# Two-layer graph network: edge mean aggregation, attention softmax, residual normalisation

A Trainium2 kernel in Tile, and a series of changes to it. Each change is traced through the code, then its result is given.

Phase `p0` loads indices and weights, transposes index rows on TensorE, projects the nodes, gathers the first `RAW` source groups into `ring`, and computes `flag`, a run-time value that tells whether the windowed path `near()` or the general path `far()` applies. `near()` makes two passes over `GN` = 196 groups of 512 edges: `e0` sums messages per window of 96 nodes into `sum_t`, and `e1` does the attention softmax per macro of up to 12 groups and sums into `out_t`. Each pass is a software pipeline written out step by step under `tc.manual_schedule()`, with node blocks of 128 rows handled at steps derived from `FINAL`. Tile inserts the semaphores between TensorE, VectorE, ScalarE, gpsimd gathers and SP DMAs, and a tag's buffers bound how far one queue runs ahead of another. A last phase normalises over all nodes and writes the output.

## The inputs

The reference program's inputs, by name, type and shape:

~~~text
x: float32 [6250, 128]
src: int32 [100000]
dst: int32 [100000]
edge_attr_64: float32 [100000, 64]
L0_gnn_W_edge: float32 [64, 128]
L0_gnn_W_ne: float32 [256, 128]
L0_gnn_b_ne: float32 [128]
L0_gnn_W_self: float32 [128, 128]
L0_gnn_b_self: float32 [128]
L1_gnn_w_l: float32 [128, 128]
L1_gnn_b_l: float32 [128]
L1_gnn_w_r: float32 [128, 128]
L1_gnn_b_r: float32 [128]
L1_gnn_att: float32 [4, 32]
L1_gnn_bias: float32 [128]
L1_gnn_ln_w: float32 [128]
L1_gnn_ln_b: float32 [128]
~~~

## The kernel

This version passes the check below. Parts that the changes do not touch are left out, as marked.

~~~python
import itertools
from contextlib import ExitStack
import concourse.bass as bass
import concourse.tile as tile
from concourse import mybir
from concourse.masks import make_identity
from concourse._compat import with_exitstack
F32 = mybir.dt.float32
F32R = mybir.dt.float32r
I32 = mybir.dt.int32
AF = mybir.ActivationFunctionType
OP = mybir.AluOpType
AX = mybir.AxisListType
SP = mybir.EngineType.SP
P = 128
N = 6250
E = 100000
D = 128
DE = 64
H, C = 4, 32
SLOPE = 0.2
EPS = 1e-5
NB = -(-N // P)
NP = NB * P
TAIL = N - (NB - 1) * P
BG = 7
NG = NB // BG
G = 4
CH = 16
T = 784
NR = NP + P
HW = C + 1
BIG = 1e30
W = 96
GN = T // G
S = G * P
LAG = 2
def least(g):
    return N * (max(g - LAG, 0) / GN) ** 2
FINAL = [next((c for c in range(GN - 1) if least(c + 1) - 1 >= (b + 1) * P), GN - 1) for b in range(NB)]
TV = -(-E // P)
NOWHERE = 1e6
RAW = 15
MACROS = (12,) * 15 + (9, 7)
AHEAD = 4
BUFS = 30
MG = max(MACROS)
HV = C + 2
CR, CC = 125, 800
TR = 112
LAST = E - (P - 1) * T
K0 = G
K1 = 3 * G
RA, RB = 2, 4
W0 = D + 1
WX = D
WM = WX + H
W1 = WM + H * HW
@with_exitstack
def gnn_resnorm(
    ctx: ExitStack,
    tc: tile.TileContext,
    x, src, dst, ea, w_edge, w_ne, b_ne, w_self, b_self,
    w_l, b_l, w_r, b_r, att, bias, ln_w, ln_b, out,
):
    nc = tc.nc
    PSUM = bass.MemoryType.PSUM
    const = ctx.enter_context(tc.tile_pool(name="const", bufs=1))
    dram = ctx.enter_context(tc.tile_pool(name="dram", bufs=1, space=bass.MemoryType.DRAM))
    xw_t = dram.tile([NP, D], F32, name="xw_t")
    xl_t = dram.tile([NP, D], F32, name="xl_t")
    def blocks(t, c0, c1, g):
        return t[g * BG * P:(g + 1) * BG * P, c0:c1].rearrange("(b p) d -> p b d", p=P)
    const_t = {}
    def keep(name, *shape, dtype=F32):
        const_t[name] = const.tile(list(shape), dtype, name=name)
        return const_t[name]
    ident, ones, valid = keep("ident", P, P), keep("ones", P, P), keep("valid", P, 1)
    wc, w_xs, b_xs = keep("wc", P, 2 * D), keep("w_xs", P, 2 * D), keep("b_xs", P, 2 * D)
    w_lr, b_lr = keep("w_lr", P, 2 * D), keep("b_lr", P, 2 * D)
    att_b, bias_b, lnw_b, lnb_b = (keep(f"row_{n}", P, D) for n in ("att", "bias", "ln_w", "ln_b"))
    flag = keep("flag", 1, 1, dtype=I32)
    fst = keep("fst", 1, GN, dtype=I32)
    fst_f = keep("fst_f", 1, GN)
    dpad = dram.tile([1, E + 2 * S], F32, name="dpad")
    src_i = keep("src_i", P, T, dtype=I32)
    dl = keep("dl", P, T)
    nb = keep("nb", P, GN)
    sel = keep("sel", P, GN)
    iota_w, iota_p = keep("iota_w", P, W), keep("iota_p", P, 1)
    lself = keep("lself", P, NB, H)
    x1 = keep("x1", P, NB, D)
    xl = keep("xl", P, NB, D)
    stat = keep("stat", P, NB, nc.vector.BN_AGGR_DIM)
    ring = keep("ring", P, BUFS, G, D)
    def over(t, n):
        return t.unsqueeze(1).to_broadcast([t.shape[0], n, t.shape[1]])
    def spread(t, n):
        return t.unsqueeze(2).to_broadcast([t.shape[0], t.shape[1], n])
    def moments(pool, y):
        n = y.shape[1]
        st = pool.tile([P, n, nc.vector.BN_STATS_DIM], F32, name=f"ln_st{n}")
        mv = pool.tile([P, n, nc.vector.BN_AGGR_DIM], F32, name=f"ln_mv{n}")
# ... lines 104 to 106 left out
        rs = pool.tile([P, n], F32, name=f"ln_rs{n}")
# ... lines 108 to 110 left out
    def normed(pool, y, z, mv, rs, act=False):
        n = y.shape[1]
        nc.vector.reciprocal(rs, rs)
        if act:
            nm = pool.tile([P, n], F32, name=f"ln_nm{n}")
# ... lines 116 to 122 left out
    def first_nodes(pool, bank, lag):
        XB = {}
        def load(g):
            xb = XB[g] = pool.tile([P, BG, D], F32, name="xb", bufs=3)
# ... lines 127 to 140 left out
        for b in range(NB + lag):
            yield
            if b < NB:
# ... lines 144 to 146 left out
                xT = turned[b] = pool.tile([P, D], F32, name="nT", bufs=4)
# ... lines 148 to 152 left out
            if i == 0:
                xw[g] = pool.tile([P, BG, D], F32, name="xw", bufs=2)
# ... lines 155 to 164 left out
    def first_output(pool, b0, s):
        n = s.shape[1]
        bs = slice(b0, b0 + n)
        rc = pool.tile([P, n], F32, name=f"rc{n}")
        nc.vector.tensor_scalar(rc, s[:, :, D], 1.0, None, op0=OP.max)
        nc.vector.reciprocal(rc, rc)
        y = pool.tile([P, n, D], F32, name=f"y{n}")
        nc.vector.tensor_tensor(y, s[:, :, 0:D], spread(rc, D), op=OP.mult)
        nc.vector.tensor_add(y, y, x1[:, bs, :])
        return y, *moments(pool, y)
    def turn(b, bank):
        nc.tensor.transpose(bank[:, 2 * D:3 * D], x1[:, b, :], ident)
    def times_lr(pool, bank):
        xT = pool.tile([P, D], F32, name="xT")
        nc.scalar.copy(xT, bank[:, 2 * D:3 * D])
        nc.tensor.matmul(bank[:, 0:2 * D], xT, w_lr, start=True, stop=True)
    def second_input(pool, banks, b0, r):
# ... lines 182 to 185 left out
        for b in range(n):
            nc.vector.tensor_add(r[:, b, 0:D], banks[b][:, D:2 * D], b_lr[:, D:])
        y = pool.tile([P, n, D], F32, name=f"y{n}")
# ... lines 189 to 192 left out
    def ready(pool, b0, n, lnw_r=lnw_b):
        bs = slice(b0, b0 + n)
        st = pool.tile([P, n, nc.vector.BN_STATS_DIM], F32, name=f"rd_st{n}")
        for b in range(n):
            nc.vector.bn_stats(st[:, b, :], xl[:, b0 + b, :])
            nc.vector.bn_aggr(stat[:, b0 + b, :], st[:, b, :])
        nc.vector.tensor_tensor(xl[:, bs, :], xl[:, bs, :], over(lnw_r, n), op=OP.mult)
    def gather(to, table, index, t):
        nc.gpsimd.indirect_dma_start(
            out=to, out_offset=None, in_=table[0:min(table.shape[0], NP), :],
            in_offset=bass.IndirectOffsetOnAxis(ap=index[:, t:t + 1], axis=0))
    def tiles_of(g):
        return range(g * G, min((g + 1) * G, TV))
    XG = {}
    slots = itertools.cycle(range(BUFS))
    def gather_group(g, table):
        XG[g] = ring[:, next(slots)]
        if len(tiles_of(g)) < G:
            nc.vector.memset(XG[g], 0.0)
        for t in tiles_of(g):
            gather(XG[g][:, t - g * G, :], table, src_i, t)
    with tc.tile_pool(name="p0", bufs=1) as pool, tc.tile_pool(name="p0p", bufs=1, space=PSUM) as ps, \
            tc.manual_schedule():
        LR = T // TR - 1
        FULL = E // P
        def rows_of(name, ap, pad):
            rows = pool.tile([TR, LR + 1, P], I32, name=name)
            nc.vector.memset(rows[:, LR, :], pad)
            o = LR * TR
            nc.sync.dma_start(rows[:, 0:LR, :], ap[0:o * P].rearrange("(c r p) -> r c p", r=TR, p=P))
            nc.sync.dma_start(rows[0:FULL - o, LR, :], ap[o * P:FULL * P].rearrange("(r p) -> r p", p=P))
            return rows
        def spare_row(rows, ap):
            r = FULL - LR * TR
            nc.sync.dma_start(rows[r:r + 1, LR, 0:E - FULL * P], ap[FULL * P:E].rearrange("(r p) -> r p", r=1))
        def turned(rows, name):
            rf = pool.tile([TR, LR + 1, P], F32, name=name)
            for c in range(LR + 1):
                nc.vector.tensor_copy(rf[:, c, :], rows[:, c, :])
                pt = ps.tile([P, TR], F32, name="pt", bufs=2)
                nc.tensor.transpose(pt, rf[:, c, :], ident[0:TR, 0:TR])
                yield c, pt
        def on_each(t, ap):
            nc.sync.dma_start(t, bass.AP(tensor=ap.tensor, offset=ap.offset, ap=[[0, P], [1, D]]))
        nodes = first_nodes(pool, lambda: ps.tile([P, 4 * D], F32, name="bank", bufs=4), 2)
        make_identity(nc, ident)
        s_rows = rows_of("s_rows", src, 0)
        nc.scalar.dma_start(fst, bass.AP(tensor=dst.tensor, offset=dst.offset, ap=[[S, 1], [S, GN], [1, 1]]))
        nc.scalar.dma_start(w_xs[:, 0:D], w_ne[0:D, :])
        nc.scalar.dma_start(w_xs[:, D:], w_self)
        d = pool.tile([CR, CC + 1], I32, name="d")
        nc.vector.memset(d[:, CC:], 2 * N)
        nc.sync.dma_start(d[0:CR - 1], bass.AP(tensor=dst.tensor, offset=dst.offset, ap=[[CC, CR - 1], [1, CC + 1]]))
        nc.sync.dma_start(d[CR - 1:CR, 0:CC], dst[E - CC:E].rearrange("(p t) -> p t", p=1))
        next(nodes)
# ... lines 248 to 250 left out
        lim = pool.tile([1, GN], F32, name="lim")
        for t, step, base, p in ((lim, GN, -LAG, 0), (iota_w, W, 0, 0), (iota_p, 1, 0, 1)):
            nc.gpsimd.iota(t, pattern=[[1, step]], base=base, channel_multiplier=p, allow_small_or_imprecise_dtypes=True)
        spare_row(s_rows, src)
        for k, v in enumerate((b_ne, b_self)):
            on_each(b_xs[:, k * D:(k + 1) * D], v)
        next(nodes)
        we2 = pool.tile([P, D], F32, name="we2")
        wn2 = pool.tile([P, D], F32, name="wn2")
        nc.sync.dma_start(we2[0:DE], w_edge)
        nc.sync.dma_start(we2[DE:], w_edge)
        nc.sync.dma_start(wn2, w_ne[D:, :])
        next(nodes)
        d_rows = rows_of("d_rows", dst, int(NOWHERE))
        spare_row(d_rows, dst)
        nc.sync.dma_start(w_lr[:, 0:D], w_l)
        nc.sync.dma_start(w_lr[:, D:], w_r)
        for t, v in ((b_lr[:, 0:D], b_l), (b_lr[:, D:], b_r), (att_b, att), (bias_b, bias), (lnw_b, ln_w), (lnb_b, ln_b)):
            on_each(t, v)
        def sources():
            before = None
            for c, pt in itertools.chain(turned(s_rows, "s_f"), ((None, None),)):
                if before is not None:
                    nc.vector.tensor_copy(src_i[:, before[0] * TR:(before[0] + 1) * TR], before[1])
                    if before[0] == 0:
                        for g in range(RAW):
                            gather_group(g, x)
                before = c, pt
        def w_product():
            pt = ps.tile([P, TR + D], F32, name="one")
            nc.tensor.transpose(pt[:, 0:D], we2, ident)
            weT = pool.tile([P, D], F32, name="weT")
            nc.vector.tensor_copy(weT, pt[:, 0:D])
            pw = ps.tile([P, TR + D], F32, name="one")
            nc.tensor.matmul(pw[:, 0:D], weT, wn2, start=True, stop=True)
            nc.vector.memset(wc, 0.0)
            nc.vector.tensor_copy(wc[0:DE, 0:D], pw[0:DE, 0:D])
            nc.vector.tensor_copy(wc[DE:, D:], pw[DE:, 0:D])
        nbad = pool.tile([CR, 1], F32, name="nbad")
        def unsorted_pairs():
            df = pool.tile([CR, CC], F32, name="df")
            nc.vector.tensor_copy(df, d[:, 0:CC])
            nc.sync.dma_start(dpad[0:1, 1:1 + E].rearrange("o (p t) -> (o p) t", p=CR), df)
            fill = pool.tile([1, 2 * S], F32, name="fill")
            nc.vector.memset(fill, NOWHERE)
            nc.sync.dma_start(dpad[0:1, 0:1], fill[:, 0:1])
            nc.sync.dma_start(dpad[0:1, 1 + E:], fill[:, 1:])
            bad = pool.tile([CR, CC], F32, name="bad")
            nc.vector.tensor_tensor(bad, d[:, 0:CC], d[:, 1:], op=OP.is_gt)
            nc.vector.tensor_reduce(nbad, bad, AX.X, OP.add)
        def bad_windows():
            tot = ps.tile([P, TR + D], F32, name="one")
            nc.tensor.matmul(tot[0:1, 0:1], ones[0:CR, 0:1], nbad, start=True, stop=True)
            nc.vector.memset(fst[:, 0:1], 0)
            nc.vector.tensor_copy(fst_f, fst)
            span = pool.tile([1, 2, GN], F32, name="span")
            nc.vector.memset(span[:, 0, GN - 1:], float(N))
            nc.vector.tensor_copy(span[:, 0, 0:GN - 1], fst_f[:, 1:])
            nc.vector.tensor_sub(span[:, 0, :], span[:, 0, :], fst_f)
            nc.vector.tensor_scalar(span[:, 0, :], span[:, 0, :], float(W), None, op0=OP.is_ge)
            nc.vector.tensor_scalar(lim, lim, 0.0, N ** 0.5 / GN, op0=OP.max, op1=OP.mult)
            nc.vector.tensor_tensor(lim, lim, lim, op=OP.mult)
            nc.vector.tensor_scalar(lim, lim, 0.5, None, op0=OP.subtract)
            nc.vector.tensor_tensor(span[:, 1, :], fst_f, lim, op=OP.is_lt)
            nspan = pool.tile([1, 1], F32, name="nspan")
            nc.vector.tensor_reduce(nspan, span, AX.XY, OP.add)
            nc.vector.tensor_tensor(flag, tot[0:1, 0:1], nspan, op=OP.add)
        def destinations():
            pb = ps.tile([P, TR + D], F32, name="one")
            nc.tensor.matmul(pb[:, 0:GN], ones[0:1, :], fst_f, start=True, stop=True)
            bb = pool.tile([P, GN], F32, name="bb")
            nc.vector.tensor_copy(bb, pb[:, 0:GN])
            nc.vector.tensor_scalar(nb, bb, iota_p, -1.0, op0=OP.add, op1=OP.mult)
            step = pool.tile([P, GN], F32, name="step")
            nc.vector.memset(step, 0.0)
            nc.vector.tensor_sub(step[:, 1:], bb[:, 1:], bb[:, 0:GN - 1])
            nc.vector.tensor_scalar(sel, step, iota_p, None, op0=OP.is_equal)
            yield
            before = None
            for c, pt in itertools.chain(turned(d_rows, "d_f"), ((None, None),)):
                if before is not None:
                    t0, t1 = before[0] * TR, (before[0] + 1) * TR
                    nc.vector.tensor_sub(dl[:, t0:t1].rearrange("p (g k) -> p g k", k=G),
                                         before[1].rearrange("p (g k) -> p g k", k=G),
                                         spread(bb[:, t0 // G:t1 // G], G))
                before = c, pt
                yield
        def biases():
            nc.vector.tensor_add(b_lr[:, 0:D], b_lr[:, 0:D], bias_b)
            nc.vector.tensor_sub(b_lr[:, D:], b_lr[:, D:], bias_b)
        sources()
        unsorted_pairs()
        bad_windows()
        rest = None
        for b, _ in enumerate(nodes):
            if b == 12:
                w_product()
            elif b == 20:
                rest = destinations()
            elif b == 40:
                biases()
            if rest is not None:
                next(rest, None)
    def near():
        ctx = ExitStack()
        with ctx:
            keep = ctx.enter_context(tc.tile_pool(name="near", bufs=1))
            sum_t = dram.tile([NR, W0], F32, name="sum_t")
            xr_t = dram.tile([NR, D], F32, name="xr_t")
            out_t = dram.tile([NR, H * HV], F32, name="out_t")
            kps = ctx.enter_context(tc.tile_pool(name="nearp", bufs=1, space=PSUM))
            rows_q = kps.tile([P, W + D], F32, name="rows_q")
            iota_q, lnw_q = rows_q[:, 0:W], rows_q[:, W:]
            nc.vector.tensor_copy(iota_q, iota_w)
            nc.vector.tensor_copy(lnw_q, lnw_b)
            zero = keep.tile([P, H * HV], F32, name="zero")
            nc.vector.memset(zero, 0.0)
# ... lines 368 to 371 left out
            def onehot(pool, g, dtype):
                a = pool.tile([P, G, W], dtype, name="a")
                nc.vector.tensor_tensor(a, over(iota_q, G), spread(dl[:, g * G:(g + 1) * G], W), op=OP.is_equal)
                return a
            def first_row(g):
                return nc.values_load(fst[0:1, g:g + 1], engines=(SP,), min_val=0, max_val=N - 1,
                                      skip_runtime_bounds_check_because="a destination, from 0 to N - 1")
            with tc.tile_pool(name="e0", bufs=3) as pool, tc.tile_pool(name="e0p", bufs=2, space=PSUM) as ps, \
                    tc.tile_pool(name="e0q", bufs=1, space=PSUM) as ps1, tc.manual_schedule():
                msgs = []
                for i in range(3):
                    m = pool.tile([P, G, 2, W0], F32R, name=f"msg{i}", bufs=1)
# ... lines 384 to 386 left out
                pt = ps1.tile([P, 2, G // 2, P], F32, name="pt")
                EF, FT, PX, XS, PH, OH, PA, WIN = {}, {}, {}, {}, {}, {}, {}, {}
                def load_edges(c):
                    f = EF[c] = pool.tile([P, CH, DE], F32, name="ef")
# ... lines 391 to 398 left out
                def turn_edges(g):
                    c, o = divmod(g * G, CH)
                    for i in range(G // 2):
                        nc.tensor.transpose(pt[:, g % 2, i, :], EF[c][:, o + 2 * i:o + 2 * i + 2, :], ident)
                def copy_edges(g):
                    FT[g] = pool.tile([P, G // 2, P], F32, name="fT")
                    nc.scalar.copy(FT[g], pt[:, g % 2])
                def turn_sources(g):
                    PX[g] = ps.tile([P, G, D], F32, name="ph", bufs=3)
                    for j in range(G):
                        nc.tensor.transpose(PX[g][:, j, :], XG[g][:, j, :], ident)
                def copy_sources(g):
                    XS[g] = pool.tile([P, G, D], F32, name="xs", bufs=2)
                    nc.scalar.copy(XS[g], PX.pop(g))
                def project(g):
                    ph = PH[g] = ps.tile([P, G, D], F32, name="ph", bufs=3)
# ... lines 415 to 423 left out
                def add_sources(g):
                    nc.vector.tensor_add(PH[g], PH[g], over(b_xs[:, 0:D], G) if g < RAW else XG[g])
                    XG.pop(g)
                def upper(g):
                    nc.scalar.activation(msgs[g % 3][:, :, 0, 0:D], PH[g], AF.Relu)
                def lower(g):
                    msg = msgs[g % 3]
                    nc.vector.scalar_tensor_tensor(msg[:, :, 1, 0:D], PH.pop(g), 0.0,
                                                   msg[:, :, 0, 0:D].bitcast(F32), op0=OP.max, op1=OP.subtract)
                def sum_up(g):
                    pa = PA[g] = ps.tile([W, 2, W0], F32, name="pa")
                    a = OH.pop(g)
                    for j in range(G):
                        nc.tensor.matmul(pa, a[:, j, :], msgs[g % 3][:, j], start=j == 0, stop=j == G - 1)
                    if g > 0:
                        nc.tensor.matmul(pa[0:1, 0, :], sel[0:W, g:g + 1], WIN[g - 1], start=False, stop=True,
                                         skip_group_check=True)
                def window(g):
                    WIN[g] = pool.tile([W, W0], F32, name="win", bufs=4)
                    nc.vector.tensor_reduce(WIN[g], PA.pop(g).rearrange("p k c -> p c k"), AX.X, OP.add)
                def store_window(g):
                    nc.sync.dma_start(sum_t[bass.ds(first_row(g), W), :], WIN[g])
                    WIN.pop(g - 1, None)
                def rows_of(t, b0, n):
                    return t[b0 * P:(b0 + n) * P, :].rearrange("(b p) d -> p b d", p=P)
                SUMS, ROWS, NORM, BANK = {}, {}, {}, {}
                def f_load(b0, n):
                    SUMS[b0] = pool.tile([P, n, W0], F32, name=f"s{n}")
                    nc.sync.dma_start(SUMS[b0], rows_of(sum_t, b0, n))
                def f_mean(b0, n):
                    NORM[b0] = first_output(pool, b0, SUMS.pop(b0))
                def f_norm(b0, n):
                    y, mv, rs = NORM.pop(b0)
                    normed(pool, y, x1[:, b0:b0 + n, :], mv, rs)
                def f_turn(b0, n):
                    BANK[b0] = [ps1.tile([P, 3 * D], F32, name="pw") if n == 1 else
                                ps.tile([P, G * D], F32, name="ph", bufs=3) for _ in range(n)]
                    for i, p in enumerate(BANK[b0]):
                        turn(b0 + i, p)
                def f_times(b0, n):
                    for p in BANK[b0]:
                        times_lr(pool, p)
                def f_rows(b0, n):
                    ROWS[b0] = pool.tile([P, n, D], F32, name=f"r{n}")
                    second_input(pool, BANK.pop(b0), b0, ROWS[b0])
                def f_store(b0, n):
                    nc.sync.dma_start(rows_of(xl_t, b0, n), xl[:, b0:b0 + n, :])
                    nc.sync.dma_start(rows_of(xr_t, b0, n), ROWS.pop(b0))
                BEFORE = 4
                last = sum(c >= GN - 2 for c in FINAL)
                steps = {}
                WAY = (f_load, f_mean, f_norm, f_turn, f_times, f_rows, f_store)
                for b in range(NB - last):
                    for i, f in zip((1, 3, 4, 5, 6, 7, 8) if FINAL[b] < GN - 10 else (0, 2, 2, 4, 4, 5, 5), WAY):
                        steps.setdefault(FINAL[b] + BEFORE + i, []).append((f, b, 1))
                for i, f in enumerate(WAY):
                    steps.setdefault(GN + BEFORE + (i - 1 if i < 2 else i), []).append((f, NB - last, last))
                PEs, DVEs, SPs = (f_turn, f_times), (f_mean, f_norm, f_rows), (f_load, f_store)
                def block_steps(s, kinds):
                    for f, b, n in steps.get(s, ()):
                        if f in kinds:
                            f(b, n)
                for c in range(2):
                    load_edges(c)
                for s in range(-2, max(steps) + 1):
                    def group(i):
                        return s - i if 0 <= s - i < GN else None
                    def do(f, i):
                        if group(i) is not None:
                            f(group(i))
                    if group(0) is not None and s * G % CH == 0 and s * G // CH + 2 < T // CH:
                        load_edges(s * G // CH + 2)
                    if 0 <= s and s + RAW < GN:
                        gather_group(s + RAW, xw_t)
                    do(copy_edges, -1)
                    if group(0) is not None and s < RAW:
                        copy_sources(s)
                    do(project, 0)
# ... lines 502 to 515 left out
            with tc.tile_pool(name="e1", bufs=3) as pool, tc.tile_pool(name="e1m", bufs=2) as mp, \
                    tc.tile_pool(name="e1c", bufs=1) as cp, \
                    tc.tile_pool(name="e1p", bufs=2, space=PSUM) as ps, \
                    tc.tile_pool(name="e1q", bufs=1, space=PSUM) as ps1, tc.manual_schedule():
                att_c = cp.tile([P, 1], F32, name="att_c")
                nc.sync.dma_start(att_c, att.rearrange("h (c o) -> (h c) o", o=1))
                attw = {}
                for mg in sorted(set(MACROS)):
                    attw[mg] = cp.tile([P, (H + 1) * mg], F32, name=f"attw{mg}")
# ... lines 525 to 528 left out
                XR, DS, PZ, Z, OH, V, PA, WIN, OUTS = {}, {}, {}, {}, {}, {}, {}, {}, {}
                def load_rows(g):
                    XR[g] = pool.tile([W, D], F32, name="xr", bufs=9)
                    nc.sync.dma_start(XR[g], xr_t[bass.ds(first_row(g), W), :])
                    DS[g] = pool.tile([W, S], F32, name="ds", bufs=9)
                    nc.sync.dma_start(DS[g], bass.AP(tensor=dpad.tensor, offset=dpad.offset + 1 + g * S,
                                                     ap=[[0, W], [1, S]]))
                def onehot_t(g):
                    nc.scalar.activation(DS[g], DS[g], AF.Abs, bias=nb[0:W, g:g + 1])
                    nc.scalar.activation(DS[g], DS[g], AF.Relu, bias=ones[0:W, 0:1], scale=-1.0)
                def both(g):
                    pz = PZ[g] = ps.tile([P, S], F32, name="pz")
                    for j in range(G):
                        nc.tensor.matmul(pz[:, j * P:(j + 1) * P], XG[g][:, j, :], ident, is_transpose=True,
                                         start=j == 0, stop=False, skip_group_check=True)
                    nc.tensor.matmul(pz, XR.pop(g), DS.pop(g), start=False, stop=True, skip_group_check=True)
                def copy_both(g):
                    Z[g] = pool.tile([P, S], F32, name="z")
                    nc.scalar.copy(Z[g], PZ[g])
                def leaky(g):
                    nc.vector.scalar_tensor_tensor(Z[g], Z[g], SLOPE, PZ.pop(g), op0=OP.mult, op1=OP.max)
                class Macro:
                    def __init__(self, g0, mg):
                        self.g0, self.mg, self.R = g0, mg, H * mg
# ... lines 553 to 557 left out
                def logits(g):
                    m = of[g]
                    i = g - m.g0
                    if i == 0:
                        m.plg = ps.tile([m.R, S], F32, name="plg")
                    nc.tensor.matmul(m.plg, attw[m.mg][:, m.mg - i:m.mg - i + m.R], Z.pop(g), start=i == 0,
                                     stop=i == m.mg - 1)
                carry = cp.tile([1, H], F32, name="carry")
                nc.vector.memset(carry, -BIG)
                def m_load(m):
                    m.dm = mp.tile([m.R, S + 2], F32, name="dm")
                    for h in range(H):
                        nc.sync.dma_start(m.dm[h * m.mg:(h + 1) * m.mg, :],
                                          bass.AP(tensor=dpad.tensor, offset=dpad.offset + m.g0 * S,
                                                  ap=[[S, m.mg], [1, S + 2]]))
                def m_logits(m):
                    m.lg = mp.tile([m.R, S], F32, name="lg")
                    nc.scalar.copy(m.lg, m.plg)
                    m.pen = mp.tile([m.R, S + 1], F32, name="pen")
                    nc.vector.tensor_tensor(m.pen, m.dm[:, 1:], m.dm[:, 0:S + 1], op=OP.not_equal)
                    nc.vector.tensor_scalar(m.pen, m.pen, -BIG, None, op0=OP.mult)
                def m_forward(m):
                    m.fw = mp.tile([m.R, S], F32, name="fw", bufs=1)
                    nc.vector.tensor_tensor_scan(m.fw, m.pen[:, 0:S], m.lg, -BIG, op0=OP.add, op1=OP.max)
                def m_back(m):
                    m.sm = mp.tile([m.R, S], F32, name="sm", bufs=1)
                    nc.vector.tensor_tensor_scan(m.sm[:, ::-1], m.pen[:, S:0:-1], m.fw[:, ::-1], -BIG,
                                                 op0=OP.add, op1=OP.max)
                    m.ends = mp.tile([m.R, 2], F32, name="ends")
# ... lines 587 to 589 left out
                def m_ends(m):
                    m.pe = ps1.tile([P, S], F32, name="pw")
                    for i in range(2):
                        nc.tensor.transpose(m.pe[0:1, i * P:i * P + m.R], m.ends[:, i:i + 1], ident[0:m.R, 0:m.R])
                def m_groups(m):
                    mg = m.mg
                    seq = mp.tile([1, 2, H, mg + 1], F32, name="seq")
# ... lines 597 to 601 left out
                    run = mp.tile([1, H, mg + 1], F32, name="run")
# ... lines 603 to 607 left out
                    m.prev_r = mp.tile([1, H, mg], F32, name="prev_r")
                    nc.vector.tensor_copy(m.prev_r, run[:, :, 0:mg])
                def m_before(m):
                    m.pv = ps1.tile([P, S], F32, name="pw")
                    nc.tensor.matmul(m.pv[0:m.R, 0:1], m.prev_r.rearrange("p h g -> p (h g)"), ones[0:1, 0:1],
                                     start=True, stop=True)
                def m_maxima(m):
                    R = m.R
                    prev = mp.tile([R, 1], F32, name="prev")
                    nc.vector.tensor_copy(prev, m.pv[0:R, 0:1])
                    fp = mp.tile([R, S], F32, name="fp", bufs=1)
                    nc.vector.tensor_scalar(fp, m.dm[:, 1:S + 1], m.dm[:, 0:1], -BIG, op0=OP.not_equal, op1=OP.mult)
                    m.mx = mp.tile([R, S], F32, name="mx")
                    nc.vector.scalar_tensor_tensor(m.mx, fp, prev, m.sm, op0=OP.add, op1=OP.max)
                    nc.vector.tensor_sub(m.lg, m.lg, m.mx)
                    m.sc = mp.tile([R, 1], F32, name="sc")
# ... lines 624 to 627 left out
                def by_edge(m, i, t):
                    m.pw = ps1.tile([P, S], F32, name="pw")
                    for j in range(G):
                        nc.tensor.transpose(m.pw[:, j * m.R:(j + 1) * m.R], t[:, j * P:(j + 1) * P],
                                            ident[0:m.R, 0:m.R])
                def keep_by_edge(m, i):
                    nc.scalar.copy(m.wm[:, :, i].rearrange("p j h g -> p j (h g)"),
                                   m.pw[:, 0:G * m.R].rearrange("p (j r) -> p j r", j=G))
                def m_weights(m):
                    R = m.R
                    m.wm = mp.tile([P, G, 2, H, m.mg], F32, name="wm")
                    dg = mp.tile([R, R], F32, name="dg")
                    nc.vector.tensor_scalar(dg, ident[0:R, 0:R], m.sc, None, op0=OP.mult)
                    nc.vector.scalar_tensor_tensor(m.mx, m.pen[:, 1:], -1.0, m.mx, op0=OP.is_lt, op1=OP.mult)
                    by_edge(m, 0, m.lg)
                    nc.tensor.matmul(m.pw[:, G * R:(G + 1) * R], ones[0:R, :], dg, start=True, stop=True)
                def m_left(m):
                    keep_by_edge(m, 0)
                    m.cb = mp.tile([P, H, m.mg], F32, name="cb")
                    nc.vector.tensor_copy(m.cb, m.pw[:, G * m.R:(G + 1) * m.R].rearrange("p (h g) -> p h g", h=H))
                    by_edge(m, 1, m.mx)
                def m_ready(m):
                    keep_by_edge(m, 1)
                M_STEPS = (m_logits, m_forward, m_back, m_ends, m_groups, m_before, m_maxima, m_weights, m_left,
                           m_ready)
                def values_w(u):
                    m = of[u]
                    V[u] = pool.tile([P, G, H, HV], F32, name="v")
                    nc.scalar.copy(V[u][:, :, :, 0:2], m.wm[:, :, :, :, u - m.g0].rearrange("p j k h -> p j h k"))
                def values(u):
                    m = of[u]
                    nc.vector.tensor_tensor(V[u][:, :, :, 2:], XG.pop(u).rearrange("p j (h c) -> p j h c", h=H),
                                            m.wm[:, :, 0, :, u - m.g0].unsqueeze(3).to_broadcast([P, G, H, C]),
                                            op=OP.mult)
                def sums(u):
                    m = of[u]
                    a, v = OH.pop(u), V.pop(u)
                    pa = PA[u] = ps.tile([W, H * HV], F32, name="pa")
# ... lines 666 to 668 left out
                    if u > 0:
                        old = pool.tile([W, H, HV], F32, name="old")
# ... lines 671 to 674 left out
                def keep_sums(u):
                    WIN[u] = pool.tile([W, H * HV], F32, name="win", bufs=4)
                    nc.scalar.copy(WIN[u], PA[u])
                def store_sums(u):
                    nc.sync.dma_start(out_t[bass.ds(first_row(u), W), :], WIN.pop(u))
                def out_load(b0, n):
                    OUTS[b0] = pool.tile([P, n, H, HV], F32, name=f"s{n}")
                    nc.sync.dma_start(OUTS[b0], out_t[b0 * P:(b0 + n) * P, :].rearrange("(b p) (h c) -> p b h c",
                                                                                        p=P, h=H))
                def out_weights(b0, n):
                    bs = slice(b0, b0 + n)
                    s = OUTS[b0]
                    m0 = pool.tile([P, n, H], F32, name=f"m0{n}")
                    nc.vector.tensor_scalar(m0, s[:, :, :, 0], 0.5, -BIG, op0=OP.is_lt, op1=OP.mult)
                    nc.vector.tensor_add(m0, m0, s[:, :, :, 1])
                    mm = pool.tile([P, n, H], F32, name=f"mm{n}")
                    nc.vector.tensor_tensor(mm, lself[:, bs, :], m0, op=OP.max)
                    f = pool.tile([P, 2, n, H], F32, name=f"f{n}")
# ... lines 693 to 696 left out
                def output(b0, n):
                    bs = slice(b0, b0 + n)
                    s, f = OUTS.pop(b0)
                    den = pool.tile([P, n, H], F32, name=f"den{n}")
# ... lines 701 to 710 left out
                at = {}
                def plan(s, f, *of_what):
                    at.setdefault(s, []).append((f, of_what))
                def planned(s, only=None, but=()):
                    for f, of_what in at.get(s, ()):
                        if f not in but and (only is None or f in only):
                            f(*of_what)
                when, busy = {}, {}
                begin = []
                for k, m in enumerate(MS):
                    begin.append(max(m.g0 + m.mg + 2, begin[k - 1] + 6 if k else 0))
                    plan(max(m.g0 + 1, begin[k - 2] + 7 if k > 1 else 0), m_load, m)
                    for i, f in enumerate(M_STEPS):
                        plan(begin[k] + i, f, m)
                    for u in range(m.g0, m.g0 + m.mg):
                        s = max(begin[k] + len(M_STEPS) + 1, when.get(u - 1, 0))
                        while busy.get(s, 0) >= (1 if s < GN - 30 else 2):
                            s += 1
                        when[u] = s
                        busy[s] = busy.get(s, 0) + 1
                        assert s - 1 - (u - AHEAD) < BUFS
                due = {}
                for u in range(GN):
                    due.setdefault(when[u], []).append(u)
                stop = max(when.values())
                for b in range(NB - last):
                    s = when[FINAL[b]] + 1
                    for i, f in ((1, out_load), (4, out_weights), (5, output)):
                        plan(s + i, f, b, 1)
                    stop = max(stop, s + 5)
                stop += 1
                for i, f in enumerate((out_load, out_weights, output)):
                    plan(when[GN - 1] + 1 if i == 0 else stop, f, NB - last, last)
                early = 7
                for g in range(early):
                    load_rows(g)
                for g in range(AHEAD):
                    gather_group(g, xl_t)
                onehot_t(0)
                FIRST = (m_load, out_load, m_logits)
                for s in range(stop + 1):
                    if s + AHEAD < GN:
                        gather_group(s + AHEAD, xl_t)
                    for u in due.get(s - 1, ()):
                        store_sums(u) if u in WIN else None
                    planned(s, only=FIRST)
                    if s + early < GN:
                        load_rows(s + early)
                    if 0 <= s - 1 < GN:
                        copy_both(s - 1)
# ... lines 761 to 776 left out
    def far():
        with tc.tile_pool(name="far", bufs=1) as keep:
            sum_t = [dram.tile([NR, W0], F32, name=f"sum_t{k}") for k in range(K0)]
            run_t = [dram.tile([NR, W1], F32, name=f"run_t{k}") for k in range(K1)]
            earlier = keep.tile([P, P], F32, name="earlier")
            nc.gpsimd.affine_select(out=earlier, in_=ones, pattern=[[-1, P]], compare_op=OP.is_gt, fill=0.0,
                                    base=0, channel_multiplier=1)
            spare = keep.tile([P, 1], F32, name="spare")
            nc.gpsimd.iota(spare, pattern=[[0, 1]], base=NP, channel_multiplier=1,
                           allow_small_or_imprecise_dtypes=True)
            def edges_of(name, ap, fill):
                t = keep.tile([P, T], I32, name=name)
                nc.vector.memset(t, fill)
                for p0, p1 in ((0, 112), (112, P - 1)):
                    nc.sync.dma_start(t[p0:p1], ap[p0 * T:p1 * T].rearrange("(p t) -> p t", t=T))
                nc.sync.dma_start(t[P - 1:P, 0:LAST], ap[(P - 1) * T:E].rearrange("(p t) -> p t", p=1))
                return t
            src_i = edges_of("src_j", src, 0)
            dst_i = edges_of("dst_j", dst, N)
            dst_f = keep.tile([P, T], F32, name="dst_f")
            nc.vector.tensor_copy(dst_f, dst_i)
            dst_s = keep.tile([P, T], F32, name="dst_s")
            nc.vector.tensor_scalar(dst_s, dst_f, spare, None, op0=OP.subtract)
            put_i = keep.tile([P, T], I32, name="put_i")
            with tc.tile_pool(name="z0", bufs=1) as pool:
                zero = pool.tile([P, NR // P * W0], F32, name="zero")
# ... lines 803 to 805 left out
            def same(ps, pool, g):
                pd = ps.tile([P, G, P], F32, name="pd", bufs=2)
                for j in range(G):
                    t = g * G + j
                    nc.tensor.transpose(pd[:, j, :], dst_f[:, t:t + 1].to_broadcast([P, P]), ident)
                eq = pool.tile([P, G, P], F32, name="eq")
                nc.vector.tensor_tensor(eq, pd, spread(dst_f[:, g * G:(g + 1) * G], P), op=OP.is_equal)
                return eq
            with tc.tile_pool(name="f0", bufs=3) as pool, tc.tile_pool(name="f0p", bufs=2, space=PSUM) as ps:
                msgs = []
                for i in range(3):
                    m = pool.tile([P, G, W0], F32, name=f"msg{i}", bufs=1)
                    nc.vector.memset(m[:, :, D:], 1.0)
                    msgs.append(m)
                EF, XG = {}, {}
                def load_edges(c):
                    f = EF[c] = pool.tile([P, CH, DE], F32, name="ef")
# ... lines 823 to 828 left out
                def gather0(g):
                    XG[g] = pool.tile([P, G, D], F32, name="xg", bufs=4)
                    for j in range(G):
                        gather(XG[g][:, j, :], xw_t, src_i, g * G + j)
# ... lines 833 to 838 left out
                for g in range(T // G):
# ... lines 840 to 845 left out
                    cnt = pool.tile([P, G], F32, name="cnt")
                    tmp = pool.tile([P, G, P], F32, name="tmp")
                    nc.vector.tensor_tensor(tmp, eq, over(earlier, G), op=OP.mult)
                    nc.vector.tensor_reduce(cnt, tmp, AX.X, OP.add)
                    first = pool.tile([P, G], F32, name="first")
# ... lines 851 to 853 left out
                    pt = ps.tile([P, G // 2, P], F32, name="pt")
                    for a in range(G // 2):
                        nc.tensor.transpose(pt[:, a, :], EF[c][:, o + 2 * a:o + 2 * a + 2, :], ident)
                    fT = pool.tile([P, G // 2, P], F32, name="fT")
                    nc.scalar.copy(fT, pt)
                    ph = ps.tile([P, G, D], F32, name="ph")
# ... lines 860 to 865 left out
                    rows = pool.tile([P, G, W0], F32, name="rows")
                    for a in range(G // 2):
                        pa = ps.tile([P, 2, W0], F32, name="pa")
# ... lines 869 to 878 left out
            with tc.tile_pool(name="m1", bufs=2) as pool, tc.tile_pool(name="m1p", bufs=2, space=PSUM) as ps:
                for g in range(NG):
                    b0 = g * BG
                    s = pool.tile([P, K0, BG, W0], F32, name="s")
# ... lines 883 to 888 left out
                    r = pool.tile([P, BG, W1], F32, name="r")
                    nc.gpsimd.memset(r[:, :, WM:], 0.0)
                    banks = []
                    for b in range(BG):
                        banks.append(ps.tile([P, 3 * D], F32, name="pw", bufs=BG))
# ... lines 894 to 900 left out
            with tc.tile_pool(name="f1", bufs=3) as pool, tc.tile_pool(name="f1s", bufs=2) as pool2, \
                    tc.tile_pool(name="f1p", bufs=1, space=PSUM) as ps:
                XG, RG = {}, {}
                def gather_xl(g):
                    XG[g] = pool.tile([P, G, D], F32, name="xg", bufs=RB)
                    for j in range(G):
                        gather(XG[g][:, j, :], xl_t, src_i, g * G + j)
                def gather_run(g):
                    RG[g] = pool.tile([P, G, W1], F32, name="rg", bufs=RB)
                    for j in range(G):
                        t = g * G + j
                        gather(RG[g][:, j, :], run_t[t % K1], dst_i, t)
# ... lines 913 to 915 left out
                for g in range(T // G):
# ... lines 917 to 919 left out
                    e = pool2.tile([P, G, D], F32, name="e")
# ... lines 921 to 923 left out
                    lg = pool2.tile([P, G, H], F32, name="lg")
                    nc.vector.tensor_reduce(lg, e.rearrange("p g (h c) -> p g h c", h=H), AX.X, OP.add)
                    eq = same(ps, pool2, g)
                    pen = pool2.tile([P, G, P], F32, name="pen")
                    nc.vector.tensor_scalar(pen, eq, 1.0, BIG, op0=OP.subtract, op1=OP.mult)
                    mx = pool2.tile([P, G, H], F32, name="mx")
                    for j in range(G):
                        pb = ps.tile([P, H, P], F32, name="pb", bufs=4)
                        for h in range(H):
                            nc.tensor.transpose(pb[:, h, :], lg[:, j, h:h + 1].to_broadcast([P, P]), ident)
                        ml = pool2.tile([P, H, P], F32, name="ml")
# ... lines 935 to 937 left out
                    w = pool2.tile([P, G, 2, H], F32, name="w")
# ... lines 939 to 941 left out
                    v = pool2.tile([P, G, H, HW], F32, name="v")
# ... lines 943 to 949 left out
                    for a in range(G // 2):
                        pa = ps.tile([P, 2, H * HW], F32, name="pa", bufs=2)
# ... lines 952 to 965 left out
            with tc.tile_pool(name="n2f", bufs=1) as pool:
                for g in range(NG):
                    bs = slice(g * BG, (g + 1) * BG)
                    s = pool.tile([P, K1, BG, W1 - WX], F32, name="s")
                    for k in range(K1):
                        (nc.sync, nc.scalar)[k % 2].dma_start(s[:, k], blocks(run_t[k], WX, W1, g))
                    m = pool.tile([P, BG, H], F32, name="m")
# ... lines 973 to 975 left out
                    f = pool.tile([P, K1 + 1, BG, H], F32, name="f")
# ... lines 977 to 980 left out
                    a = pool.tile([P, BG, H, HW], F32, name="a")
# ... lines 982 to 988 left out
                    rc = pool.tile([P, BG, H], F32, name="rc")
# ... lines 990 to 998 left out
    with tc.tile_pool(name="n2", bufs=3) as pool, tc.tile_pool(name="n2p", bufs=1, space=PSUM) as ps:
        nc.vector.tensor_scalar(stat[:, NB - 1, :], stat[:, NB - 1, :], valid, None, op0=OP.mult)
        def total(one):
            p = ps.tile([P, 1], F32, name="tot")
            nc.tensor.matmul(p, ones, one, start=True, stop=True)
            r = pool.tile([P, 1], F32, name="mean", bufs=2)
            nc.vector.tensor_scalar(r, p, 1.0 / N, None, op0=OP.mult)
            return r
        one = pool.tile([P, 1], F32, name="one")
        nc.vector.tensor_reduce(one, stat[:, :, 0], AX.X, OP.add)
        mean = total(one)
        dev = pool.tile([P, NB], F32, name="dev", bufs=1)
# ... lines 1011 to 1014 left out
        two = pool.tile([P, 1], F32, name="two")
# ... lines 1016 to 1020 left out
        mi = pool.tile([P, 1], F32, name="mi", bufs=1)
        nc.vector.scalar_tensor_tensor(mi, mean, -1.0, inv, op0=OP.mult, op1=OP.mult)
        wn = pool.tile([P, D], F32, name="wn", bufs=1)
        nc.vector.scalar_tensor_tensor(wn, lnw_b, mi, lnb_b, op0=OP.mult, op1=OP.add)
        for g in range(NG):
            b0 = g * BG
            bs = slice(b0, b0 + BG)
            y = pool.tile([P, BG, D], F32, name="y")
            nc.vector.scalar_tensor_tensor(y, xl[:, bs, :], inv, x1[:, bs, :], op0=OP.mult, op1=OP.add)
            nc.vector.tensor_add(y, y, over(wn, BG))
            z = pool.tile([P, BG, D], F32, name="z")
# ... lines 1032 to 1037 left out
_INS = ["x", "src", "dst", "edge_attr_64", "L0_gnn_W_edge", "L0_gnn_W_ne", "L0_gnn_b_ne", "L0_gnn_W_self",
        "L0_gnn_b_self", "L1_gnn_w_l", "L1_gnn_b_l", "L1_gnn_w_r", "L1_gnn_b_r", "L1_gnn_att", "L1_gnn_bias",
        "L1_gnn_ln_w", "L1_gnn_ln_b"]
_OUTS = [((N, D), "float32")]
def kernel(**inputs):
# ... lines 1043 to 1049 left out
    for name in _INS:
        a = _np.ascontiguousarray(inputs[name])
        arrays[f"in_{name}_dram"] = a
        args.append(nc.dram_tensor(f"in_{name}_dram", a.shape, _mybir.dt.from_np(a.dtype), kind="ExternalInput").ap())
    for i, (shape, dtype) in enumerate(_OUTS):
        dt = _mybir.dt.from_np(_np.dtype(dtype))
        args.append(nc.dram_tensor(f"out_{i}_dram", shape, dt, kind="ExternalOutput").ap())
# ... lines 1057 to 1062 left out
~~~

## The check

Each version is built for the chip and then run in the instruction-level simulator with its race detector on. The run must end, and the outputs must be finite and agree with the reference within bounds. A version can fail by a data race (a PSUM bank conflict among them), a semaphore race, a deadlock, NaN or inf, wrong values, a read of memory that it has not written, or a refusal by the build. The simulator fills memory that was never written with NaN and refuses most reads of bytes that still belong to an earlier tile. Tile gives a tile its slot at its first write; tiles of one tag take their slots in the order in which the code first writes them, while other ready work may be reordered; a deadlock over slots is found when the kernel is built.

## Change 1, to the kernel above

~~~diff
--- before.py
+++ after.py
@@ -741,7 +741,8 @@
                 stop += 1
                 for i, f in enumerate((out_load, out_weights, output)):
                     plan(when[GN - 1] + 1 if i == 0 else stop, f, NB - last, last)
-                early = 7
+                early = 4
+                assert GN % 2 == 0
                 for g in range(early):
                     load_rows(g)
                 for g in range(AHEAD):
~~~

The change lowers `early` in the `e1` pass from 7 to 4, so rows are loaded fewer steps ahead, and adds an assertion that `GN` is even. Two things are to be checked: whether `load_rows(g)` still comes in the code before `onehot_t(g)` and `both(g)` use `DS[g]` and `XR[g]`, and whether `GN`, computed as `T // G`, satisfies the assertion.

With `early` = 4, `load_rows(0)` to `load_rows(3)` are issued before the loop, ahead of `onehot_t(0)`. Step `s` issues `load_rows(s + early)`, so group g from 4 on is loaded in step g - 4. `onehot_t(0)` is the only one issued in front of the loop, so at one group per step the loop reaches `onehot_t` for group s + 1 in step `s`, three steps after that group's load. `both(g)` multiplies by the one-hot left in `DS[g]` and follows it. The entries exist when they are popped, and Tile makes the readers wait for the DMA.

The `xr` and `ds` tags keep nine slots. Group g + 9, which takes over group g's slot, is loaded in step g + 5. `copy_both(g)` stands in step g + 1 and needs the `PZ[g]` that `both(g)` writes, so the old readers come first in the code.

`GN` is `T // G` = 784 // 4 = 196, and 196 % 2 is 0. The assertion holds while the kernel is being built and emits no instruction.

Verdict: it passes the check.

Result: the version passed the check.

## Change 2, to the kernel above

~~~diff
--- before.py
+++ after.py
@@ -40,7 +40,7 @@
 FINAL = [next((c for c in range(GN - 1) if least(c + 1) - 1 >= (b + 1) * P), GN - 1) for b in range(NB)]
 TV = -(-E // P)
 NOWHERE = 1e6
-RAW = 15
+RAW = 12
 MACROS = (12,) * 15 + (9, 7)
 AHEAD = 4
 BUFS = 30
@@ -183,7 +183,6 @@
         bs = slice(b0, b0 + n)
         for b in range(n):
             nc.vector.tensor_add(xl[:, b0 + b, :], banks[b][:, 0:D], b_lr[:, 0:D])
-        for b in range(n):
             nc.vector.tensor_add(r[:, b, 0:D], banks[b][:, D:2 * D], b_lr[:, D:])
         y = pool.tile([P, n, D], F32, name=f"y{n}")
         nc.vector.tensor_add(y, xl[:, bs, :], r[:, :, 0:D])
@@ -240,11 +239,10 @@
         nc.scalar.dma_start(fst, bass.AP(tensor=dst.tensor, offset=dst.offset, ap=[[S, 1], [S, GN], [1, 1]]))
         nc.scalar.dma_start(w_xs[:, 0:D], w_ne[0:D, :])
         nc.scalar.dma_start(w_xs[:, D:], w_self)
+        next(nodes)
         d = pool.tile([CR, CC + 1], I32, name="d")
         nc.vector.memset(d[:, CC:], 2 * N)
         nc.sync.dma_start(d[0:CR - 1], bass.AP(tensor=dst.tensor, offset=dst.offset, ap=[[CC, CR - 1], [1, CC + 1]]))
-        nc.sync.dma_start(d[CR - 1:CR, 0:CC], dst[E - CC:E].rearrange("(p t) -> p t", p=1))
-        next(nodes)
         nc.vector.memset(ones, 1.0)
         nc.gpsimd.affine_select(out=valid, in_=ones[:, 0:1], pattern=[[0, 1]], compare_op=OP.is_gt, fill=0.0,
                                 base=TAIL, channel_multiplier=-1)
@@ -254,6 +252,7 @@
         spare_row(s_rows, src)
         for k, v in enumerate((b_ne, b_self)):
             on_each(b_xs[:, k * D:(k + 1) * D], v)
+        nc.sync.dma_start(d[CR - 1:CR, 0:CC], dst[E - CC:E].rearrange("(p t) -> p t", p=1))
         next(nodes)
         we2 = pool.tile([P, D], F32, name="we2")
         wn2 = pool.tile([P, D], F32, name="wn2")
@@ -325,27 +324,24 @@
             nc.vector.memset(step, 0.0)
             nc.vector.tensor_sub(step[:, 1:], bb[:, 1:], bb[:, 0:GN - 1])
             nc.vector.tensor_scalar(sel, step, iota_p, None, op0=OP.is_equal)
-            yield
-            before = None
-            for c, pt in itertools.chain(turned(d_rows, "d_f"), ((None, None),)):
-                if before is not None:
-                    t0, t1 = before[0] * TR, (before[0] + 1) * TR
-                    nc.vector.tensor_sub(dl[:, t0:t1].rearrange("p (g k) -> p g k", k=G),
-                                         before[1].rearrange("p (g k) -> p g k", k=G),
-                                         spread(bb[:, t0 // G:t1 // G], G))
-                before = c, pt
+            for c, pt in turned(d_rows, "d_f"):
+                nc.vector.tensor_sub(dl[:, c * TR:(c + 1) * TR].rearrange("p (g k) -> p g k", k=G),
+                                     pt.rearrange("p (g k) -> p g k", k=G),
+                                     spread(bb[:, c * TR // G:(c + 1) * TR // G], G))
                 yield
         def biases():
             nc.vector.tensor_add(b_lr[:, 0:D], b_lr[:, 0:D], bias_b)
             nc.vector.tensor_sub(b_lr[:, D:], b_lr[:, D:], bias_b)
         sources()
-        unsorted_pairs()
-        bad_windows()
         rest = None
         for b, _ in enumerate(nodes):
-            if b == 12:
+            if b == 4:
+                unsorted_pairs()
+            elif b == 8:
+                bad_windows()
+            elif b == 12:
                 w_product()
-            elif b == 20:
+            elif b == 16:
                 rest = destinations()
             elif b == 40:
                 biases()
@@ -470,14 +466,14 @@
                     nc.sync.dma_start(rows_of(xl_t, b0, n), xl[:, b0:b0 + n, :])
                     nc.sync.dma_start(rows_of(xr_t, b0, n), ROWS.pop(b0))
                 BEFORE = 4
-                last = sum(c >= GN - 2 for c in FINAL)
+                last = sum(c == GN - 1 for c in FINAL)
                 steps = {}
-                WAY = (f_load, f_mean, f_norm, f_turn, f_times, f_rows, f_store)
                 for b in range(NB - last):
-                    for i, f in zip((1, 3, 4, 5, 6, 7, 8) if FINAL[b] < GN - 10 else (0, 2, 2, 4, 4, 5, 5), WAY):
+                    for i, f in ((1, f_load), (3, f_mean), (4, f_norm), (5, f_turn), (6, f_times), (7, f_rows),
+                                 (8, f_store)):
                         steps.setdefault(FINAL[b] + BEFORE + i, []).append((f, b, 1))
-                for i, f in enumerate(WAY):
-                    steps.setdefault(GN + BEFORE + (i - 1 if i < 2 else i), []).append((f, NB - last, last))
+                for i, f in enumerate((f_load, f_mean, f_norm, f_turn, f_times, f_rows, f_store)):
+                    steps.setdefault(GN + BEFORE + (0 if i == 0 else 7 + i), []).append((f, NB - last, last))
                 PEs, DVEs, SPs = (f_turn, f_times), (f_mean, f_norm, f_rows), (f_load, f_store)
                 def block_steps(s, kinds):
                     for f, b, n in steps.get(s, ()):
~~~

The change lowers `RAW` to 12, reorders the set-up work around `nodes`, drops the delay in `destinations`, and gives the `e0` block steps new times with a smaller final batch. Two things are to be checked: whether `d`, `nbad`, `fst_f` and `bb` are each written in the code before their readers, and whether every `f_load` follows the last `store_window` that touches its rows of `sum_t`.

`d` gets column `CC` from the memset, rows 0 to 123 from one DMA, and row 124 from the DMA after the `b_xs` loads. Its reader `unsorted_pairs` runs at `b == 4` and writes `nbad`, which `bad_windows` sums at `b == 8`. That call also writes `fst_f`. `destinations`, started at `b == 16`, spreads `fst_f` into `bb` before the seven `dl` subtractions that use it. The single `one` bank goes from `tot` at 8 to `w_product` at 12 to `pb` at 16, each read out before the next. Every writer stands ahead of its reader.

The `lim` test and `least(c + 1) - 1 >= (b + 1) * P` put every window after group `FINAL[b]` beyond block b's rows. The kernel above loads blocks 43 to 45 complete in step `FINAL[b] + 4`. Now every single block loads in `FINAL[b] + 5`, and the final two, with `FINAL` 195, in step 200, which is 195 + 5. No load precedes its last store. The `FINAL` values of single blocks are at least two apart, so no `f_turn` falls in an earlier step than the previous block's `f_rows`, which frees `pw`; blocks 41 and 42 above already meet in one step. `RAW` = 12 shifts the first `xw_t` gather to group 12 consistently.

Verdict: it passes the check.

Result: the version passed the check.

## Change 3, on top of change 2

~~~diff
--- before.py
+++ after.py
@@ -92,7 +92,7 @@
     x1 = keep("x1", P, NB, D)
     xl = keep("xl", P, NB, D)
     stat = keep("stat", P, NB, nc.vector.BN_AGGR_DIM)
-    ring = keep("ring", P, BUFS, G, D)
+    gathered = ctx.enter_context(tc.tile_pool(name="gathered", bufs=BUFS))
     def over(t, n):
         return t.unsqueeze(1).to_broadcast([t.shape[0], n, t.shape[1]])
     def spread(t, n):
@@ -203,9 +203,8 @@
     def tiles_of(g):
         return range(g * G, min((g + 1) * G, TV))
     XG = {}
-    slots = itertools.cycle(range(BUFS))
     def gather_group(g, table):
-        XG[g] = ring[:, next(slots)]
+        XG[g] = gathered.tile([P, G, D], F32, name="xg")
         if len(tiles_of(g)) < G:
             nc.vector.memset(XG[g], 0.0)
         for t in tiles_of(g):
~~~

The change replaces the fixed `ring` tile and its `slots` counter with a pool `gathered` of `BUFS` buffers, from which `gather_group` takes a new tile each time. Two things are to be checked: whether every `xg` tile's last reader lets its slot go before the gather `BUFS` groups later needs it, and whether tiles gathered in `p0` keep their contents until `near()` reads them.

In `e1`, groups 0 to 3 are gathered before the loop and group s + 4 in step `s`. `begin[0]` is 12 + 2 = 14, and the ten `M_STEPS` put `when[0]` at 14 + 10 + 1 = 25. In step 14, groups 0 to 17 therefore hold 18 `xg` slots, none of them past `values`, the line that pops it.

The 12 tiles of `sources()` are first written in `p0` and read in `near()`. `flag` is a run-time value that chooses `near()` or `far()`, and a conditional block is scheduled as one unit, so a tile brought in from outside is given back only behind it. Their contents survive, but so do their claims: 12 + 18 = 30 = `BUFS`, and group 18's gather in step 14 has no slot.

That gather waits for `values(0)`, which needs `m.wm`, filled in step 22 by a chain that passes through `m_before` on TensorE in step 19. TensorE keeps program order, and `both(18)`, needed by `copy_both(18)` early in step 19, stands ahead of `m_before` and waits for that same gather. The circle is closed, and the build finds it.

Verdict: it deadlocks.

Result: the version deadlocked.

~~~text
DeadlockException: Deadlock detected!
Tile xg_10308 (needed by I-10311, InstDMACopy from kernel.py::200) is waiting for a slot of tag 'xg' (without tag= or offset=, a tile's tag is its name) of pool 'gathered' (bufs=30); all of that tag's slots are held by xg_10015, xg_10047, xg_10079, xg_10111, xg_10143, xg_10175, xg_10207, xg_10239, xg_10271, xg_156, xg_169, xg_182, xg_195, xg_208, xg_221, xg_234, xg_247, xg_260, xg_273, xg_286, xg_299, xg_9800, xg_9813, xg_9826, xg_9839, xg_9854, xg_9882, xg_9918, xg_9951, xg_9983.
Tile xr_10541 (needed by I-10545, InstDMACopy from kernel.py::527) is waiting for a slot of tag 'xr' (without tag= or offset=, a tile's tag is its name) of pool 'e1' (bufs=9); all of that tag's slots are held by xr_10220, xr_10252, xr_10289, xr_10326, xr_10359, xr_10393, xr_10430, xr_10465, xr_10507.
[cut]
~~~

## Change 4, to the kernel above

~~~diff
--- before.py
+++ after.py
@@ -528,11 +528,13 @@
                         nc.vector.tensor_copy(attw[mg][hs, (h + 1) * mg:(h + 1) * mg + 1], att_c[hs])
                 XR, DS, PZ, Z, OH, V, PA, WIN, OUTS = {}, {}, {}, {}, {}, {}, {}, {}, {}
                 def load_rows(g):
-                    XR[g] = pool.tile([W, D], F32, name="xr", bufs=9)
+                    XR[g] = pool.tile([W, D], F32, name="xr", bufs=6)
                     nc.sync.dma_start(XR[g], xr_t[bass.ds(first_row(g), W), :])
-                    DS[g] = pool.tile([W, S], F32, name="ds", bufs=9)
-                    nc.sync.dma_start(DS[g], bass.AP(tensor=dpad.tensor, offset=dpad.offset + 1 + g * S,
-                                                     ap=[[0, W], [1, S]]))
+                    if g % 2 == 0:
+                        ds = pool.tile([W, 2 * S], F32, name="ds", bufs=3)
+                        DS[g], DS[g + 1] = ds[:, 0:S], ds[:, S:]
+                        nc.sync.dma_start(ds, bass.AP(tensor=dpad.tensor, offset=dpad.offset + 1 + g * S,
+                                                      ap=[[0, W], [1, 2 * S]]))
                 def onehot_t(g):
                     nc.scalar.activation(DS[g], DS[g], AF.Abs, bias=nb[0:W, g:g + 1])
                     nc.scalar.activation(DS[g], DS[g], AF.Relu, bias=ones[0:W, 0:1], scale=-1.0)
~~~

The change makes `load_rows` fetch `ds` for two groups in one DMA into three double-width buffers, and cuts `xr` from nine buffers to six. Two things are to be checked: whether the `xr` and `ds` slots can be released in time for loads issued `early` groups ahead, and whether each half of `ds` holds its group's destinations, with the last pair's read inside `dpad`.

`load_rows(6)`, issued before the loop, is the seventh `xr` tile for six slots and the fourth `ds` tile for three. Its `xr` needs `both(0)` and its `ds`, the pair 6 and 7, needs `both(1)`, the last reader of the pair 0 and 1. In general the load of group g waits for nothing past `both(g - 5)`. SP stops there, but `both(g - 5)` uses rows and destinations queued earlier on SP, and an `XG` entry gathered on gpsimd. `m_load`, which SP also carries, is planned eight or more steps before `m_logits`, while `copy_both(g - 5)` comes three steps after the load. `store_sums(u)` stands at most behind `both(when[u] + 2)`, and its one of four `win` slots is wanted again by group u + 4, two or more steps after `when[u]`, as a step takes at most two groups. The slots are released and no circle forms.

The DMA starts at `dpad` element 1 + g * 512 and runs 1024 elements, so `ds[:, S:]` begins at 1 + (g + 1) * 512, group g + 1's first destination. The last pair starts at group 194 and ends before element 100353, while `dpad` has 100000 + 1024 = 101024, all written in `unsorted_pairs`. `GN` = 196 is even, so `DS[195]` exists.

Verdict: it passes the check.

Result: the version passed the check.
